# A change to a kernel

A Trainium2 kernel in raw Bass. Each change is traced through the code before it is run; then its result is given, and at the end why.

## The inputs

From the reference program:

~~~python
kernel_name = 'mk_xattn_ffn_d2_seqx_r8_659a2a'
~~~

The reference program's inputs, by name, type and shape:

~~~text
x: float32 [16, 56, 256]
ctx_2048: float32 [16, 1500, 256]
L0_xattn_Wq: float32 [256, 256]
L0_xattn_bq: float32 [256]
L0_xattn_Wkv: float32 [256, 512]
L0_xattn_bkv: float32 [512]
L0_xattn_Wp: float32 [256, 256]
L0_xattn_bp: float32 [256]
L0_ffn_gate_w: float32 [256, 32]
L0_ffn_wg: float32 [32, 256, 96]
L0_ffn_wu: float32 [32, 256, 96]
L0_ffn_wd: float32 [32, 96, 256]
L0_ffn_sg: float32 [256, 192]
L0_ffn_su: float32 [256, 192]
L0_ffn_sd: float32 [192, 256]
L1_xattn_decay: float32 []
L1_xattn_W_in: float32 [256, 256]
L1_xattn_b_in: float32 [256]
L1_xattn_W_out: float32 [256, 256]
L1_xattn_b_out: float32 [256]
L1_xattn_gamma: float32 [256]
L1_xattn_beta: float32 [256]
L1_ffn_router_w: float32 [8, 256]
L1_ffn_w1: float32 [8, 352, 256]
L1_ffn_w2: float32 [8, 256, 176]
~~~

## The kernel

This version passes the check below. Parts that the changes do not touch are left out, as marked.

~~~python
import math
from contextlib import ExitStack
import concourse.bass as bass
from concourse import mybir
BATCH, SEQ, DIM = 16, 56, 256
TOK = BATCH * SEQ
LCTX = 1500
NKEY = BATCH * LCTX
HEADS, HDIM = 16, 16
P = 128
NC = DIM // P
TT = 2 * SEQ
# ... lines 13 to 15 left out
KT = 125
GEN = 4
NGEN = NKEY // (KT * GEN)
# ... lines 19 to 23 left out
QB = P
NQB = TOK // QB
# ... lines 26 to 52 left out
QMAX = 127.0
EPS = 1e-5
LOG255 = math.log(255.0)
TINY = 1e-8
def build(nc, t):
# ... lines 58 to 62 left out
    def semaphore(name):
# ... lines 64 to 70 left out
    def two(name):
        return [semaphore(f"{name}{u}") for u in range(2)]
    def sbuf(st, name, shape, dt=f32):
        return st.enter_context(nc.sbuf_tensor(name, shape, dt))
    def psum(st, name, shape, dt=f32):
# ... lines 76 to 79 left out
    def dve_done(ins):
        ins.then_inc(dve_wrote, 1)
        dve.wait_ge(dve_wrote, 1).then_inc(dve_wrote, -1)
# ... lines 83 to 98 left out
    def bcast(vec, n):
        return vec.rearrange("(a n) -> a n", a=1).to_broadcast([n, vec.shape[0]])
    def halves_of(w):
        return w.rearrange("(c p) n -> p c n", p=P)
    ident = sbuf(ctx, "ident", [P, P])
    ident_b = sbuf(ctx, "ident_b", [P, P], bf16)
    resid = sbuf(ctx, "resid", [TT, NTT, DIM])
    v_scale = sbuf(ctx, "v_scale", [KT, DIM])
    summary = sbuf(ctx, "summary", [BATCH, DIM])
    v_inv = sbuf(ctx, "v_inv", [KT, DIM])
    v_amax = sbuf(ctx, "v_amax", [KT, DIM])
    av = sbuf(ctx, "av", [P, HALF])
    hT = sbuf(ctx, "hT", [P, NC, TOK])
    wp = sbuf(ctx, "wp", [P, NC, DIM])
    unit_max = sbuf(ctx, "unit_max", [QB, NQB, NCH * NPIECE])
# ... lines 114 to 127 left out
    sq = sbuf(key_st, "sq", [QB, NQB, HEADS])
    run_max = sbuf(key_st, "run_max", [QB, NQB])
    shift = sbuf(key_st, "shift", [QB, NQB])
    shift_parts = sbuf(key_st, "shift_parts", [QB, NQB, SROWS], bf16)
# ... lines 132 to 137 left out
    def constants():
        ident_ready, ident_b_ready = semaphore("ident_ready"), semaphore("ident_b_ready")
        def pool_program():
            pool_done(pool.memset(ident[:, :], 0.0))
            pool.affine_select(out=ident[:, :], in_=ident[:, :], compare_op=ALU.not_equal, fill=1.0, base=0,
                               pattern=[[-1, P]], channel_multiplier=1).then_inc(ident_ready, 1)
        def dve_program():
            dve.wait_ge(ident_ready, 1).then_inc(ident_ready, -1)
            dve.tensor_copy(ident_b[:, :], ident[:, :]).then_inc(ident_b_ready, 1)
# ... lines 147 to 155 left out
    class LayerNorm:
# ... lines 157 to 172 left out
        def normal(self, tiles):
            std = self.std[:, tiles[0]:tiles[-1] + 1]
            dve.wait_ge(self.std_ready, 1).then_inc(self.std_ready, -1)
            dve_done(dve.reciprocal(std, std))
            for i in tiles:
                last = dve.tensor_scalar(self.h[:, i, :], self.x[:, i, :], self.mv[:, i, 0:1], self.std[:, i:i + 1],
                                         ALU.subtract, ALU.mult)
# ... lines 180 to 188 left out
    def transpose_tokens(h, ps):
        for c in range(NC):
            for i in range(NTT):
                last = pe.transpose(ps[:, 2 * c + i // TPH, (i % TPH) * TT:(i % TPH + 1) * TT],
                                    h[:, i, c * P:(c + 1) * P], ident[0:TT, 0:TT])
        return last
    def copy_transposed(hT, ps):
        for c in range(NC):
            last = act.activation(hT[:, c, :].rearrange("p (b n) -> p b n", b=2), ps[:, 2 * c:2 * c + 2, 0:HALF], ACT.Copy)
# ... lines 198 to 239 left out
    def head_max(h1):
        dve_done(dve.tensor_reduce(run_max[:, :], unit_max[:, :, :], axis=AX.X, op=ALU.max))
        dve_done(dve.tensor_tensor(shift[:, :], run_max[:, :],
                                   sq[:, :, bass.ds(h1, 1)].rearrange("p b o -> p (b o)"), ALU.mult))
        dve_done(dve.tensor_scalar(shift[:, :], shift[:, :], -1.0, LOG255, ALU.mult, ALU.add))
# ... lines 245 to 252 left out
    def scaled_values(h, half):
# ... lines 254 to 256 left out
        pool_done(pool.tensor_tensor(part, part,
                                     v_inv[:, bass.ds(h * HDIM, HDIM)].rearrange("p (o d) -> p o d", o=1)
                                     .to_broadcast([KT, VTILES, HDIM]), ALU.mult))
# ... lines 260 to 265 left out
    def keys_and_values():
        st = ExitStack()
        home = e_home[:, :, :, :].rearrange("p s g n -> p (s g n)")
        cx = [home[:, u * NC * GK:(u + 1) * NC * GK].rearrange("p (c n) -> p c n", c=NC) for u in range(3)]
        lo = 3 * NC * GK
# ... lines 271 to 290 left out
        TB = HEADS * TBATCH // P
        PT = PARTS * HEADS * TBATCH
        t_home = sbuf(st, "t_home", [P, PT + PARTS * TB * KT], bf16)
        t_parts = [x.rearrange("p (r h t) -> p r h t", r=PARTS, h=HEADS) for x in (
            sbuf(st, "t_parts0", [KT, PT], bf16)[:, :], t_home[0:KT, 0:PT])]
        t_rows_sb = t_home[:, PT:].rearrange("p (r b k) -> p r b k", r=PARTS, k=KT)
        t_rest = sbuf(st, "t_rest", [KT, GEN, HEADS])
        GROUPS = NTT * HEADS
        q = t_home[0:TT, 0:2 * NTT * DIM].bitcast(f32)
        h = q.rearrange("p (t n) -> p t n", n=DIM)
        kh = k_home
        q_parts = kh[0:TT, 0:NTT * NROWS]
        lo = NTT * NROWS
        q_rows_sb = [kh[:, lo + u * TOK:lo + (u + 1) * TOK] for u in range(2)]
        lo += 2 * TOK
        wq = kh[:, lo:lo + 2 * NC * DIM].bitcast(f32).rearrange("p (c n) -> p c n", c=NC)
        lo += 2 * NC * DIM
        q_amax, q_sc = (kh[0:TT, lo + i * 2 * GROUPS:lo + (i + 1) * 2 * GROUPS].bitcast(f32) for i in range(2))
        q0_in = sbuf(st, "q0_in", [TT, NTT, PARTS, HDIM], bf16)
        norm = LayerNorm(st, resid, h, "q")
# ... lines 311 to 319 stand in the diff
        q0_turned = ps1[0].bitcast(bf16)[0:HROWS, 0:TOK]
        psp = ps_q[0:TT, :, :].rearrange("p b (i n) -> p (b i) n", n=DIM)
        wq_landed, h_ready, h_turned, hT_ready, q_ready, q_kept, sc_ready, sc_stored = (
            semaphore(n) for n in ("wq_landed", "hq_ready", "hq_turned", "hTq_ready", "q_ready", "q_kept",
                                   "q_sc_ready", "q_sc_stored"))
        q_stored = two("q_stored")
        ints_ready, qv_ready, qh_ready, qr_ready, qm_ready, ql_ready, q0_ready, q0_in_ready, q0_made = (
            semaphore(n) for n in ("q_ints_ready", "q_values_ready", "q_high_ready", "q_rest_ready", "q_mid_ready",
                                   "q_low_ready", "q0_ready", "q0_in_ready", "q0_made"))
        q_copied, qi_ready, qs_ready = (semaphore(n) for n in ("q_copied", "q_inverse_ready", "q_scaled_ready"))
        rows_kept, rows_used = semaphore("rows_kept"), semaphore("rows_used")
        chunk_stored, sq_landed, decay_landed = (semaphore(n) for n in ("chunk_stored", "sq_landed", "decay_landed"))
        v_amax_ready, v_turned, v_most_ready, v_all_ready, v_inv_ready, scales_ready, home_free = (
            semaphore(n) for n in ("v_amax_ready", "v_turned", "v_most_ready", "v_all_ready", "v_inv_ready",
                                   "scales_ready", "home_free"))
        s_full, s_free, t_copied, t_out = (semaphore(n) for n in ("s_full", "s_free", "t_copied", "t_out"))
        wkv_landed, bk_landed, bv_landed, bias_ready = (
            semaphore(n) for n in ("wkv_landed", "bk_landed", "bv_landed", "k_bias_ready"))
        cx_ld, cx_free = ([semaphore(f"{n}{u}") for u in range(3)] for n in ("cx_ld", "cx_free"))
        k_full, k_free, v_full, v_free = (semaphore(n) for n in ("k_full", "k_free", "v_full", "v_free"))
# ... lines 340 to 343 left out
        high_ready, rest_ready = semaphore("high_ready"), semaphore("rest_ready")
        mid_ready, low_ready = semaphore("mid_ready"), semaphore("low_ready")
        parts_free, rows_full, turn_free, rows_copied = (
            semaphore(n) for n in ("parts_free", "rows_full", "turn_free", "rows_copied"))
# ... lines 348 to 352 left out
        def per_group(x):
            return x.rearrange("p (g o) -> p g o", o=1).to_broadcast([TT, GROUPS, HDIM])
# ... lines 355 to 362 left out
        def per_head(x, count):
            return x.rearrange("p t (h o) -> p t h o", o=1).to_broadcast([KT, count, HEADS, HDIM])
# ... lines 365 to 367 left out
        def in_stage(n):
            return 0 <= n < NGEN
        def first_bank(n, b):
            if n < NGEN - 4:
                return ps1[(n * NQB + b) % 2]
            return (ps1[0], ps1[1], ps_k[0], ps_k[1])[((n - NGEN + 4) * NQB + b) % 4]
# ... lines 374 to 379 left out
        def sp_program():
# ... lines 381 to 391 left out
            for n in range(NGEN):
                sp.wait_ge(cx_free[n % 3], 1).then_inc(cx_free[n % 3], -1)
                if n + 3 < NGEN:
                    load_ctx(n + 3)
                if n % 2 == 1:
# ... lines 397 to 400 left out
                    if g == NGEN // 2 - 1:
# ... lines 402 to 413 left out
        def pe_program():
# ... lines 415 to 454 left out
            def pieces(n):
                def piece(b):
                    if not in_stage(n) or b >= NQB:
# ... lines 458 to 467 left out
            def project_queries():
                pe.wait_ge(wq_landed, 16).then_inc(wq_landed, -16)
                pe.wait_ge(hT_ready, 1).then_inc(hT_ready, -1)
                for i in range(NTT):
                    pe.matmul(psp[:, i, :], ones[:, 0:TT], bias[:, DIM:], start=True, stop=False)
                    for c in range(NC):
                        last = pe.matmul(psp[:, i, :], hT[:, c, i * TT:(i + 1) * TT], wq[:, c, :], start=False,
# ... lines 475 to 485 left out
                    pe.wait_ge(ql_ready, 1).then_inc(ql_ready, -1)
                ps = pst[turned.next()].rearrange("p b k -> p (b k)")
                pe.wait_ge(turn_free, 1).then_inc(turn_free, -1)
                for i in range(NTT):
                    last = pe.transpose(ps[:, i * TT:(i + 1) * TT], q_parts[:, i * NROWS + b * P:i * NROWS + (b + 1) * P],
                                        ident_b[0:TT, 0:TT])
                last.then_inc(rows_full, 1)
            pe.wait_ge(bias_ready, 1).then_inc(bias_ready, -1)
            pe.wait_ge(wkv_landed, 16).then_inc(wkv_landed, -16)
            def shift_rows():
                pe.wait_ge(shift_ready, 1).then_inc(shift_ready, -1)
                for i, lo in enumerate((0, 4)):
                    pe.wait_ge(s_free, 1).then_inc(s_free, -1)
                    for b in range(lo, min(lo + 4, NQB)):
                        last = pe.matmul(ps1[i][0:SROWS, (b - lo) * QB:(b - lo + 1) * QB], shift_parts[:, b, :],
                                         ident_b[:, :], start=True, stop=True, tile_position=(0, 0))
                    last.then_inc(shift_turned, 1)
            def turn_tops():
                pe.wait_ge(v_free, 2).then_inc(v_free, -2)
                pe.wait_ge(v_amax_ready, 1).then_inc(v_amax_ready, -1)
# ... lines 506 to 515 stand in the diff
                piece = pieces(n - 4)
                for p in range(2):
                    project(n, p, piece)
                    if n in QTURNS:
                        turn_queries(QTURNS.index(n) * 2 + p)
                    if scales_of(n, p) is not None:
                        turn_scales(*scales_of(n, p))
                    turn(n - 3, 2 * p, piece)
                    if (n, p) == (0, 1):
                        pe.wait_ge(h_ready, 1).then_inc(h_ready, -1)
                        transpose_tokens(h, ps_q).then_inc(h_turned, 1)
                    if (n, p) == (1, 0):
                        project_queries()
                    if (n, p) == (3, 0):
                        turn_first_queries()
            for n in range(NGEN - 3, NGEN):
                piece = pieces(n - 1)
                turn(n, 0, no_piece)
                for b in range(3):
                    piece(b)
                turn(n, 2, no_piece)
                for b in range(3, NQB):
                    piece(b)
# ... lines 539 to 545 stand in the diff
                piece(2 * r)
                piece(2 * r + 1)
                turn_scales(NBATCH - 1, r)
            piece(NQB - 1)
            shift_rows()
            pe.wait_ge(s_free, 4).then_inc(s_free, -4)
            pe.wait_ge(k_free, 2).then_inc(k_free, -2)
            pe.wait_ge(turn_free, 2).then_inc(turn_free, -2)
        def dve_program():
            def keys_of(m):
                return psk[m % 2][:, :, :].rearrange("p t (h d) -> p t h d", d=HDIM)
            def scale_wait():
                dve.wait_ge(scale_step, 1).then_inc(scale_step, -1)
            def quantised(m):
                n, p = divmod(m, 2)
                if p == 0:
                    dve.wait_ge(parts_free, 1).then_inc(parts_free, -1)
                made = dve.tensor_scalar(parts[n % 4][:, 2 * p:2 * p + 2, 0:DIM], scaled[m % 2][:, :, :], ROUND, ROUND,
                                         ALU.add, ALU.subtract)
                if p == 1:
                    made.then_inc(kr_ready, 1)
# ... lines 567 to 569 left out
            def maximum(n, b):
                if not in_stage(n):
                    return
                dve.wait_ge(s_full, 1).then_inc(s_full, -1)
                top = dve.tensor_reduce(unit_max[:, b, n:n + 1], first_bank(n, b)[:, 0:GK], axis=AX.X, op=ALU.max)
                if b < NQB - 1:
                    top.then_inc(s_free, 1)
                else:
                    dve_done(top)
                    dve.sem_inc(s_free, 1)
                    dve.sem_inc(rows_used, 1)
            def value_top(n, half):
                if half == 0:
                    dve.wait_ge(v_biased, 1).then_inc(v_biased, -1)
                lo, heads = n % 2 * GEN, slice(half * HEADS // 2, (half + 1) * HEADS // 2)
                vg = vb[n // 2 % 2][:, heads, lo:lo + GEN, :].rearrange("p h t d -> p h d t")
                top = v_tops[:, 1 + n % TOPS, half * P:(half + 1) * P].rearrange("p (h d) -> p h d", d=HDIM)
                dve.tensor_reduce(top, vg, axis=AX.X, op=ALU.max, apply_absolute_value=True).then_inc(top_done, 1)
            def value_seen(n, half):
                dve.wait_ge(top_done, 1).then_inc(top_done, -1)
                if n % TOPS == TOPS - 1:
                    cols = slice(half * P, (half + 1) * P)
                    lo, to = ((0, TOPS + 1), (1, 0))[n // TOPS % 2]
                    most = v_amax[:, cols] if n == NGEN - 1 else v_tops[:, to, cols]
                    tops = v_tops[:, lo:lo + TOPS + 1, cols]
                    dve_done(dve.tensor_reduce(most, tops.rearrange("p s c -> p c s"), axis=AX.X, op=ALU.max))
                if half == 1 and n % 2 == 1:
                    dve.sem_inc(v_seen, 1)
# ... lines 598 to 609 stand in the diff
                dve_done(dve.tensor_reduce(q_amax, q_groups(), axis=AX.X, op=ALU.max, apply_absolute_value=True))
                dve_done(dve.tensor_scalar(q_sc, q_amax, 1.0 / QMAX, TINY, ALU.mult, ALU.max))
                dve.sem_inc(sc_ready, 1)
                dve.reciprocal(q_amax, q_sc).then_inc(qi_ready, 1)
            def query_ints():
                dve.wait_ge(qs_ready, 1).then_inc(qs_ready, -1)
                dve_done(dve.tensor_scalar(q_part(0), q_groups(), ROUND, ROUND, ALU.add, ALU.subtract))
                dve.sem_inc(ints_ready, 2)
            dve.wait_ge(bk_landed, 32).then_inc(bk_landed, -32)
            dve_done(dve.tensor_copy(bias_part[0], bk))
            dve_done(dve.tensor_tensor(bias_rest, bk, bias_part[0], ALU.subtract))
            dve_done(dve.tensor_copy(bias_part[1], bias_rest))
            dve_done(dve.tensor_tensor(bias_part[2], bias_rest, bias_part[1], ALU.subtract))
            dve_done(dve.tensor_scalar(bias[:, :], bias_part[0], ident[0:PARTS, 0:1], None, ALU.mult))
            dve_done(dve.scalar_tensor_tensor(bias[:, :], bias_part[1], ident[0:PARTS, 1:2], bias[:, :],
                                              ALU.mult, ALU.add))
            dve_done(dve.memset(ones[:, :], 1.0))
            dve.scalar_tensor_tensor(bias[:, :], bias_part[2], ident[0:PARTS, 2:3], bias[:, :],
                                     ALU.mult, ALU.add).then_inc(bias_ready, 1)
            dve_done(dve.memset(v_tops[:, 0, :], 0.0))
# ... lines 630 to 633 left out
                dve.sem_inc(k1_free[u], 1)
                dve.sem_inc(k2_free[u], 1)
                dve.sem_inc(q1_free[u], 1)
                dve.sem_inc(q2_free[u], 1)
            dve.sem_inc(vr_free, 1)
            for m in range(2 * NGEN):
                n, p = divmod(m, 2)
                if m == 4:
                    query_scales()
                if m == 6:
                    query_ints()
                if m == 8:
                    dve.wait_ge(q0_made, 1).then_inc(q0_made, -1)
                    dve_done(dve.tensor_copy(q0[:, :], q0_turned))
                    dve.sem_inc(s_free, 1)
                    dve.sem_inc(q0_ready, 1)
                maximum(n - 4, 4 * p)
                if m > 0:
                    scaled_keys(m - 1)
                maximum(n - 4, 4 * p + 1)
# ... lines 654 to 679 stand in the diff
                if n == NGEN - 4:
                    for half in range(2):
                        value_top(NGEN - 1, half)
                        value_seen(NGEN - 1, half)
# ... lines 684 to 691 stand in the diff
            other_parts()
            for i, (lo, hi) in enumerate(((0, BANK), (BANK, TOK))):
                dve.wait_ge(shift_turned, 1).then_inc(shift_turned, -1)
                dve_done(dve.tensor_copy(q2[0][0:SROWS, lo:hi], ps1[i][0:SROWS, 0:hi - lo]))
                dve.sem_inc(s_free, 1)
            dve.sem_inc(q2_ready, 1)
            dve.wait_ge(parts_free, 4).then_inc(parts_free, -4)
        def pool_program():
            def scale_parts(n):
                batch, lo = divmod(n * GEN, TBATCH)
                high, mid, low = (t_parts[batch % 2][:, i, :, lo:lo + GEN].rearrange("p h t -> p t h")
                                  for i in range(PARTS))
                inv = k_inv[:, n * GEN:(n + 1) * GEN, :]
                pool_done(pool.tensor_copy(high, inv))
                pool_done(pool.tensor_tensor(t_rest[:, :, :], inv, high, ALU.subtract))
                pool_done(pool.tensor_copy(mid, t_rest[:, :, :]))
                pool_done(pool.tensor_tensor(low, t_rest[:, :, :], mid, ALU.subtract))
            def add_bias(n):
                pool.wait_ge(v_kept, 1).then_inc(v_kept, -1)
                lo = n % 2 * GEN
                x = vb[n // 2 % 2][:, :, lo:lo + GEN, :]
                added = pool.tensor_tensor(
                    x, x, bv[:, :].rearrange("p (h o d) -> p h o d", h=HEADS, o=1).to_broadcast([KT, HEADS, GEN, HDIM]),
                    ALU.add)
                if n % 2 == 0:
                    added.then_inc(v_biased, 1)
                else:
                    pool_done(added)
                    pool.sem_inc(v_biased, 1)
                    pool.sem_inc(v_ready, 1)
            def low_part(n):
                pool.wait_ge(mid_ready, 1).then_inc(mid_ready, -1)
                pool.tensor_tensor(part(2, n), by_head(rest[n % 2]), part(1, n), ALU.subtract).then_inc(low_ready, 1)
# ... lines 725 to 728 left out
            for n in range(NGEN):
                q4, r4 = by_head(kq[n % 2]), by_head(rest[n % 2])
                if n in (2, 3):
# ... lines 732 to 734 left out
                    made = pool.tensor_tensor(q_groups()[:, half, :], q_part(0)[:, half, :], per_group(q_sc)[:, half, :],
                                              ALU.mult)
                    if n == 3:
                        made.then_inc(qv_ready, 1)
                if n in (5, 6):
                    half = slice((n - 5) * GROUPS // 2, (n - 4) * GROUPS // 2)
                    if n == 5:
                        pool.wait_ge(qh_ready, 1).then_inc(qh_ready, -1)
                    made = pool.tensor_tensor(q_groups()[:, half, :], q_groups()[:, half, :], q_part(1)[:, half, :],
                                              ALU.subtract)
                    if n == 6:
                        made.then_inc(qr_ready, 1)
                if n in (8, 9):
                    half = slice((n - 8) * GROUPS // 2, (n - 7) * GROUPS // 2)
                    if n == 8:
                        pool.wait_ge(qm_ready, 1).then_inc(qm_ready, -1)
                    made = pool.tensor_tensor(q_part(3)[:, half, :], q_groups()[:, half, :], q_part(2)[:, half, :],
                                              ALU.subtract)
                    if n == 9:
                        made.then_inc(ql_ready, 1)
                if n == STORED - 4:
# ... lines 756 to 762 stand in the diff
                pool.wait_ge(kr_ready, 1).then_inc(kr_ready, -1)
                pool.tensor_tensor(q4, ints(n), per_head(tiles_of(k_scale, n, 0, GEN), GEN), ALU.mult)\
                    .then_inc(kq_ready, 1)
                if n > 0:
# ... lines 767 to 784 stand in the diff
                whole_values(vt0, half)
        def act_program():
            def keep_values(n, p):
                g = n // 2
                if n % 2 == 0 and p == 0 and g >= 2:
                    act.wait_ge(v_seen, 1).then_inc(v_seen, -1)
                    act.wait_ge(v_out[g % 2], 16).then_inc(v_out[g % 2], -16)
                act.wait_ge(v_full, 1).then_inc(v_full, -1)
                lo = n % 2 * GEN + 2 * p
                act.activation(vb[g % 2][:, :, lo:lo + 2, :],
                               psv[p][:, :, :].rearrange("p t (h d) -> p h t d", d=HDIM), ACT.Copy).then_inc(v_copied, 1)
            def values_kept(n, p):
                act.wait_ge(v_copied, 1).then_inc(v_copied, -1)
                act.sem_inc(v_free, 1)
                if p == 1:
                    act.sem_inc(v_kept, 1)
                    act.sem_inc(cx_free[n % 3], 1)
            def copy_rows(n, i):
                u = n % 2
                if i == 0 and n >= 2:
                    act.wait_ge(rows_out[u], 16).then_inc(rows_out[u], -16)
                    act.wait_ge(rows_used, 1).then_inc(rows_used, -1)
                act.wait_ge(rows_full, 1).then_inc(rows_full, -1)
                copied = act.activation(rows[u][:, :, i * KT:(i + 1) * KT], pst[copied_turns.next()][:, :, 0:KT], ACT.Copy)
# ... lines 809 to 816 left out
            def copy_scales(batch, r):
# ... lines 818 to 820 left out
                act.activation(t_rows_sb[:, r, :, :], pst[copied_turns.next()][:, 0:TB, 0:KT], ACT.Copy)\
# ... lines 822 to 827 left out
            def high_part(n):
                act.wait_ge(kq_ready, 1).then_inc(kq_ready, -1)
                act.activation(part(0, n), by_head(kq[n % 2]), ACT.Copy).then_inc(high_ready, 1)
            def mid_part(n):
                act.wait_ge(rest_ready, 1).then_inc(rest_ready, -1)
                act.activation(part(1, n), by_head(rest[n % 2]), ACT.Copy).then_inc(mid_ready, 1)
            v_copied = semaphore("v_copied")
            copied_turns = Count()
            def keep_queries():
                act.wait_ge(q_ready, 1).then_inc(q_ready, -1)
                for b in range(4):
                    kept = act.activation(h[:, 2 * b:2 * b + 2, :], psp[:, 2 * b:2 * b + 2, :], ACT.Copy,
# ... lines 840 to 844 left out
            def copy_queries(b):
# ... lines 846 to 849 left out
                act.activation(q_rows_sb[u], pst[copied_turns.next()].rearrange("p b k -> p (b k)")[:, 0:TOK], ACT.Copy)\
# ... lines 851 to 862 left out
            for n in range(NGEN + 4):
                if n == 3:
                    act.wait_ge(ints_ready, 1).then_inc(ints_ready, -1)
                    first = q_parts.rearrange("p (t x) -> p t x", t=NTT)[:, :, 0:HDIM]
                    for r in range(PARTS):
                        last = act.activation(q0_in[:, :, r, :], first, ACT.Copy)
                    last.then_inc(q0_in_ready, 1)
                if n == 5:
                    act.wait_ge(qv_ready, 1).then_inc(qv_ready, -1)
                    act.activation(q_part(1), q_groups(), ACT.Copy).then_inc(qh_ready, 1)
                if n == 8:
                    act.wait_ge(qr_ready, 1).then_inc(qr_ready, -1)
                    act.activation(q_part(2), q_groups(), ACT.Copy).then_inc(qm_ready, 1)
                if in_stage(n - 2) and n - 2 < NGEN - 1:
# ... lines 877 to 884 left out
                if in_stage(n):
                    values_kept(n, 0)
                if in_stage(n - 1):
                    high_part(n - 1)
                if n - 2 == NGEN - 1:
                    mid_part(n - 2)
                if n == 1:
                    keep_queries()
                if in_stage(n):
                    keep_values(n, 1)
                copy_others(n, 1)
                for i in range(2, 4) if in_stage(n - 3) else ():
                    copy_rows(n - 3, i)
                if n == 0:
                    act.wait_ge(h_turned, 1).then_inc(h_turned, -1)
                    copy_transposed(hT, ps_q).then_inc(hT_ready, 1)
                if n == QTURNS[-1] + 2:
                    for u in range(2):
                        act.wait_ge(q_stored[u], 16).then_inc(q_stored[u], -16)
                if in_stage(n):
# ... lines 905 to 910 stand in the diff
            act.activation(decay[:, :], decay[:, :], ACT.Sigmoid)
            act.activation(warm[:, :], ident[0:1, 0:1], ACT.Exp)
            act.wait_ge(t_out, 16 * SROWS).then_inc(t_out, -16 * SROWS)
            act.wait_ge(rows_used, 2).then_inc(rows_used, -2)
            act.wait_ge(v_seen, 2).then_inc(v_seen, -2)
            for u in range(2):
                act.wait_ge(rows_out[u], 16).then_inc(rows_out[u], -16)
        sp_program()
        pe_program()
        dve_program()
        pool_program()
        act_program()
        st.close()
    stage(keys_and_values)
    psA = psum(ctx, "ps_sweep1", [P, 4, BANK])
    LAST = (HEADS - 1) % (P // HDIM) * HDIM
    SPREAD = {(NCH - 2, 4): (0, 0), (NCH - 2, 12): (0, 1), (NCH - 1, 4): (1, 0), (NCH - 1, 12): (1, 1)}
    LAG = 5
    QUART = HALF // 2
    UNITS = NQB * NPIECE
# ... lines 931 to 937 left out
    def attention():
        st = ExitStack()
# ... lines 940 to 976 left out
        z_landed, raw_landed, raw_free, wp_landed, wp_last_landed, bp_landed = (
            semaphore(n) for n in ("z_landed", "raw_landed", "raw_free", "wp_landed", "wp_last_landed", "bp_landed"))
        z_ready, z_spread, scales_turned, wp_ready, wp_scaled, heads_ready = (
            semaphore(n) for n in ("z_ready", "z_spread", "scales_turned", "wp_ready", "wp_scaled", "heads_ready"))
        fold_ready, z_folded, av_folded, last_ready = (
            semaphore(n) for n in ("fold_ready", "z_folded", "av_folded", "last_ready"))
        e_ready, e_free, r_ready, e_odd, r_odd = (
            semaphore(n) for n in ("e_ready", "e_free", "r_ready", "e_odd", "r_odd"))
        ones_ready = semaphore("ones_ready")
        sums_done, av_ready, av_kept, av_stored = (
            semaphore(n) for n in ("sums_done", "av_ready", "av_kept", "av_stored"))
        bias_landed, w_landed = semaphore("bias_landed"), semaphore("w_landed")
        b_in_ready, x_sum_ready, mean_ready, proj_ready, summary_ready = (
            semaphore(n) for n in ("b_in_ready", "x_sum_ready", "mean_ready", "proj_ready", "summary_ready"))
# ... lines 991 to 1097 left out
        def pe_program():
# ... lines 1099 to 1123 left out
            def piece(n, y):
                j, at, b = n // UNITS, n % UNITS // NQB, n % NQB
# ... lines 1126 to 1135 left out
            def sums(i, u, part, head_end=False, shared=False):
# ... lines 1137 to 1161 left out
                elif part == 1:
# ... lines 1163 to 1170 left out
            def shift_rows(places):
                pe.wait_ge(shift_ready, 1).then_inc(shift_ready, -1)
                for lo in (0, 4):
                    ps = turn.next()
                    pe.wait_ge(s1_free, 1).then_inc(s1_free, -1)
                    for at in places:
                        for b in range(lo, min(lo + 4, NQB)):
# ... lines 1178 to 1187 left out
            def turn_scales():
                ps = turn.next()
                pe.wait_ge(s1_free, 1).then_inc(s1_free, -1)
                for c in range(NC):
                    last = pe.matmul(ps[:, c:c + 1], v_scale[0:1, c * P:(c + 1) * P], one[:, :], start=True, stop=True)
# ... lines 1193 to 1201 left out
            def project(tiles):
                for i in tiles:
# ... lines 1204 to 1206 left out
                    for c in range(NC):
                        rows = P if c == 0 else LAST
                        pe.matmul(psp[:, i, :], hT[0:rows, c, i * TT:(i + 1) * TT], wp[0:rows, c, :],
# ... lines 1210 to 1228 left out
            def head(h1, h2, finished, y, more):
                first, second = h1 is not None, h2 is not None
                def step_sums(i, u, head_start):
# ... lines 1232 to 1240 left out
                    elif not head_start or finished is not None:
                        sums(at + CT, 1 - u, 1 - i % 2, head_end=head_start and i == LAG - 1,
                             shared=not first and not head_start)
                def chunk(j, u, head_start, last):
# ... lines 1245 to 1267 left out
                    for i in range(CT) if first else ():
# ... lines 1269 to 1271 left out
                        for g in range(2):
                            if second:
# ... lines 1274 to 1276 left out
                                elif not head_start:
                                    exponentials(w + CT, 1 - g, 1 - u, 1 - y, False)
                                elif finished is not None:
# ... lines 1280 to 1327 left out
        def act_program():
# ... lines 1329 to 1340 left out
            def copy_sums():
                act.wait_ge(sums_done, 1).then_inc(sums_done, -1)
                act.wait_ge(av_stored, 128).then_inc(av_stored, -128)
                act.activation(av[:, :], psav[:, 0:HALF], ACT.Copy).then_inc(av_ready, 1)
# ... lines 1345 to 1357 left out
        def dve_program():
            turn = Turn()
            def piece(n, y):
                j, at, b = n // UNITS, n % UNITS // NQB, n % NQB
# ... lines 1362 to 1395 left out
            def weights():
                dve_done(dve.memset(ones_c[:, :], 1.0))
                dve_done(dve.tensor_scalar(keep[:, :], ones_c[:, :], decay[:, 0:1], None, ALU.mult))
                dve_done(dve.tensor_tensor_scan(weight[:, :], keep[:, :], ones_c[:, :], 0.0, ALU.mult, ALU.add))
                dve_done(dve.tensor_reduce(wsum[:, :], weight[:, :], axis=AX.X, op=ALU.add))
                dve_done(dve.tensor_copy(keep[:, :], weight[:, ::-1]))
            def rounded(i):
                dve.wait_ge(e_odd, 1).then_inc(e_odd, -1)
                dve.tensor_scalar(r[i % SLOTS][:, :, :], e[i % SLOTS][0:KT, :, :], 1.0, HALFWORD, ALU.mult, ALU.add)\
                   .then_inc(r_odd, 1)
            def weigh_context(b, c):
# ... lines 1407 to 1409 left out
                dve_done(dve.tensor_tensor_reduce(out=prod[:, :], in0=cb[u][:, c, :], in1=keep[:, :], scale=1.0,
                                                  scalar=0.0, op0=ALU.mult, op1=ALU.add,
# ... lines 1412 to 1418 left out
            def invert_part(i):
                part = z[:, i // 2, i % 2 * QUART:(i % 2 + 1) * QUART]
                dve_done(dve.reciprocal(part, part))
                if i == 3:
                    dve.sem_inc(z_ready, 1)
            def scale_projection():
# ... lines 1425 to 1427 left out
                for c in range(NC):
                    last = dve.tensor_tensor(wp[:, c, :], wp[:, c, :], ps[:, c:c + 1].to_broadcast([P, DIM]), ALU.mult)
# ... lines 1430 to 1437 left out
            def normalise(c, g):
# ... lines 1439 to 1441 left out
                dve_done(dve.tensor_tensor(hT[0:rows, c, g * HALF:(g + 1) * HALF], raw[0:rows, g, :], ps[0:rows, 0:HALF],
                                           ALU.mult))
# ... lines 1444 to 1446 left out
            def add_bias():
                dve.wait_ge(bp_landed, 16).then_inc(bp_landed, -16)
                dve_done(dve.tensor_tensor(resid[:, :, :], resid[:, :, :], bp[:, :].rearrange("p (o d) -> p o d", o=1)
                                           .to_broadcast([TT, NTT, DIM]), ALU.add))
            def kept_sums(j, i):
# ... lines 1452 to 1463 left out
                if (j, i) == (NCH - 1, CT - 8):
                    dve.wait_ge(bias_landed, 32).then_inc(bias_landed, -32)
                    dve.tensor_scalar(b_in[:, :], b_in[:, :], wsum[:, 0:1], None, ALU.mult).then_inc(b_in_ready, 1)
                if (j, i) == (NCH - 1, CT - 6):
                    add_bias()
            def last_head():
                dve.wait_ge(z_folded, 1).then_inc(z_folded, -1)
                dve_done(dve.reciprocal(attn_last[:, :], ps2[0][0:QUAD + HDIM, 0:HALF]))
                dve.wait_ge(av_folded, 1).then_inc(av_folded, -1)
                dve.tensor_tensor(attn_last[:, :], attn_last[:, :], ps2[1][0:QUAD + HDIM, 0:HALF], ALU.mult)\
# ... lines 1474 to 1513 left out
            for g in range(2):
                lo = g * QUAD
                dve.tensor_tensor(fold[:, g, :], ident[:, lo:lo + HDIM], ident[:, lo + 2 * QUAD:lo + 2 * QUAD + HDIM], ALU.add)
                lo += HDIM
                last = dve.tensor_tensor(fold_z[:, g, :], ident[:, lo:lo + 1].to_broadcast([P, HDIM]),
                                         ident[:, lo + 2 * QUAD:lo + 2 * QUAD + 1].to_broadcast([P, HDIM]), ALU.add)
# ... lines 1520 to 1522 left out
            for m in range(NC):
                last = dve.tensor_scalar(mean[:, m, :], ps1[0][:, m * BATCH:(m + 1) * BATCH], b_in[:, m:m + 1], 1.0 / LCTX,
                                         ALU.add, ALU.mult)
# ... lines 1526 to 1529 left out
        def pool_program():
            def rounded(i):
                pool.wait_ge(e_ready, 1).then_inc(e_ready, -1)
                pool.tensor_scalar(r[i % SLOTS][:, :, :], e[i % SLOTS][0:KT, :, :], 1.0, HALFWORD, ALU.mult, ALU.add)\
# ... lines 1534 to 1571 left out
    def turn_half(h, hT, ps, g):
        for c in range(NC):
            for i in range(TPH):
                last = pe.transpose(ps[:, 2 * g + c, i * TT:(i + 1) * TT], h[:, g * TPH + i, c * P:(c + 1) * P],
                                    ident[0:TT, 0:TT])
        return last
    def copy_half(hT, ps, g):
        for c in range(NC):
            last = act.activation(hT[:, c, g * HALF:(g + 1) * HALF], ps[:, 2 * g + c, 0:HALF], ACT.Copy)
        return last
    def project_half(hT, w, ps, g, width):
        to = routes(ps, g, width)
        for i in range(TPH):
            for c in range(NC):
                lo = g * HALF + i * TT
                last = pe.matmul(to[:, i, :], hT[:, c, lo:lo + TT], w[:, c, 0:width], start=(c == 0), stop=(c == NC - 1))
# ... lines 1588 to 1590 left out
    class Experts:
        def __init__(self, st, tag, n_exp, f, ffn):
# ... lines 1593 to 1599 left out
            (self.sel_ready, self.parts_ready, self.comb_turned, self.comb_ready, self.gate_full, self.w_full,
             self.up_full, self.gate_ready, self.w_read, self.hid_ready, self.dn_done) = (
                semaphore(n + tag) for n in ("sel_ready", "cparts_ready", "comb_turned", "comb_ready", "gate_full",
# ... lines 1603 to 1633 left out
        def copy_weights(self, g):
            act.wait_ge(self.comb_turned, 1).then_inc(self.comb_turned, -1)
            act.activation(self.combT[:, g * HALF:(g + 1) * HALF], self.ffn.ps_turn[0:self.rows, 0:HALF], ACT.Copy)\
               .then_inc(self.comb_ready, 1)
        def on_pe(self, hT, beside, used=None):
            ffn = self.ffn
            def inner(ps, x, n, g, lo):
                for c in range(NC):
                    at = c * 2 * P + lo
                    last = pe.matmul(ps[0:n, 0:HALF], ffn.gu_w[:, x, at:at + n], hT[:, c, g * HALF:(g + 1) * HALF],
# ... lines 1644 to 1692 left out
        def on_dve(self, beside):
            ffn, count = self.ffn, len(self.tiles)
            for h, x, n, g in self.steps():
                dve.wait_ge(self.gate_ready, 1).then_inc(self.gate_ready, -1)
                dve.wait_ge(self.w_full, 1).then_inc(self.w_full, -1)
                dve_done(dve.tensor_tensor(ffn.weighted[h % 2][0:n, :], ffn.ps_w[0:n, 0:HALF], ffn.gate[0:n, :], ALU.mult))
# ... lines 1699 to 1702 left out
                dve.tensor_tensor(ffn.hid[h % 2][0:n, :], ffn.ps_up[0:n, 0:HALF], ffn.weighted[h % 2][0:n, :], ALU.mult)\
# ... lines 1704 to 1739 left out
    def over_tokens(v, width):
        return v[:, :].rearrange("p (o d) -> p o d", o=1).to_broadcast([TT, TPH, width])
    def per_token(v, width):
        return v.rearrange("p (t o) -> p t o", o=1).to_broadcast([TT, TPH, width])
    class FirstBlock:
        def __init__(self, st, h, hT, ps, psb, experts):
            self.h, self.hT, self.ps, self.experts = h, hT, ps, experts
# ... lines 1747 to 1756 left out
        def on_pe(self, part, g):
            if part == 2:
                pe.wait_ge(self.h_ready, 1).then_inc(self.h_ready, -1)
                turn_half(self.h, self.hT, self.ps, g).then_inc(self.h_turned, 1)
            if part == 3:
# ... lines 1762 to 1764 left out
                project_half(self.hT, self.gw, self.ps, g, N_EXP0).then_inc(self.gated, 1)
            if part == 5:
                self.experts.turn_weights(g)
        def on_act(self, part, g):
            if part == 1:
                self.norm.on_act(range(g * TPH, (g + 1) * TPH))
            if part == 3:
                act.wait_ge(self.h_turned, 1).then_inc(self.h_turned, -1)
                copy_half(self.hT, self.ps, g).then_inc(self.hT_ready, 1)
# ... lines 1774 to 1781 left out
        def on_dve(self, part, g):
# ... lines 1783 to 1791 left out
            if part == 4:
                dve.wait_ge(self.score_ready, 1).then_inc(self.score_ready, -1)
                self.choose(self.score, self.mask, g)
                dve_done(dve.tensor_tensor(mask, mask, score[:, :, PAD0:], ALU.mult))
                dve_done(dve.tensor_reduce(total, mask, axis=AX.X, op=ALU.add))
            if part == 5:
                dve_done(dve.tensor_scalar(total, total, 1e-20, None, ALU.add))
                dve_done(dve.reciprocal(total, total))
                dve_done(dve.tensor_tensor(comb[:, :, 0:N_EXP0], mask, per_token(total, N_EXP0), ALU.mult))
# ... lines 1801 to 1804 left out
    class SecondBlock:
        def __init__(self, st, h, hT, ps, experts):
            self.h, self.hT, self.ps, self.experts = h, hT, ps, experts
# ... lines 1808 to 1820 left out
            (self.rw_landed, self.gb_landed, self.sel_ready, self.resid_ready, self.summed, self.h_ready, self.h_turned,
             self.hT_ready, self.routed, self.diff_ready, self.exp_ready) = (
                semaphore(n) for n in ("rw_landed", "gb_landed", "sel_ready", "resid_ready", "summed", "h1_ready",
                                       "h1_turned", "hT1_ready", "routed", "diff_ready", "exp_ready"))
        def on_pe(self, part, g):
# ... lines 1826 to 1833 left out
            if part == 7:
                pe.wait_ge(self.h_ready, 1).then_inc(self.h_ready, -1)
                turn_half(self.h, self.hT, self.ps, g).then_inc(self.h_turned, 1)
            if part == 8:
# ... lines 1838 to 1840 left out
                project_half(self.hT, self.rw, self.ps, g, N_EXP1).then_inc(self.routed, 1)
            if part == 10:
                self.experts.turn_weights(g)
        def on_act(self, part, g):
# ... lines 1845 to 1851 left out
            if part == 8:
                act.wait_ge(self.h_turned, 1).then_inc(self.h_turned, -1)
                copy_half(self.hT, self.ps, g).then_inc(self.hT_ready, 1)
# ... lines 1855 to 1860 left out
        def on_dve(self, part, g):
# ... lines 1862 to 1875 left out
            if part == 4:
# ... lines 1877 to 1879 left out
                dve_done(dve.tensor_tensor(h, h, over_tokens(self.gamma, DIM), ALU.mult))
# ... lines 1881 to 1890 left out
            if part == 9:
# ... lines 1892 to 1894 left out
                dve.tensor_tensor(diff, logit[:, :, PAD1:], self.top[:, of, PAD1:PAD1 + 1]
                                  .to_broadcast([TT, TPH, N_EXP1]), ALU.subtract).then_inc(self.diff_ready, 1)
            if part == 10:
                dve.wait_ge(self.exp_ready, 1).then_inc(self.exp_ready, -1)
                dve_done(dve.tensor_tensor(diff, diff, mask, ALU.mult))
                dve_done(dve.tensor_reduce(total, diff, axis=AX.X, op=ALU.add))
                dve_done(dve.reciprocal(total, total))
                dve_done(dve.tensor_tensor(self.experts.comb[:, of, :], diff, per_token(total, N_EXP1), ALU.mult))
                self.experts.split_weights(g)
    def epilogue():
        st = ExitStack()
# ... lines 1906 to 1911 left out
        one, two_ = FirstBlock(st, h, hT, ps, psb, first), SecondBlock(st, h, hT, ps, second)
# ... lines 1913 to 1936 left out
        def pe_program():
# ... lines 1938 to 1948 left out
            first.on_pe(hT, beside_first, tiles_used)
            second.on_pe(hT, beside_second)
# ... lines 1951 to 2034 left out
~~~

## The check

Each version is built for the chip and then run in the instruction-level simulator with its race detector on. The run must end, and the outputs must be finite and agree with the reference within bounds. A version can fail by a data race, a semaphore race, a deadlock, NaN or inf, wrong values, a read of memory that it has not written, or a refusal by the build. The simulator fills memory that was never written with NaN and refuses most reads of bytes that still belong to an earlier tile.

## Change 1, to the kernel above

~~~diff
--- before.py
+++ after.py
@@ -311,9 +311,9 @@
         ps_k = [psum(st, f"ps_k{i}", [P, BANK]) for i in range(2)]
         ps_v = [psum(st, f"ps_v{i}", [P, BANK]) for i in range(2)]
         psk, psv = ([x[0:KT, :].rearrange("p (t n) -> p t n", n=DIM) for x in banks] for banks in (ps_k, ps_v))
-        tops_turned, turned_tops = ps_v[0][:, 0:NC * KT].rearrange("p (c k) -> p c k", k=KT), ps_v[1][0:KT, 0:DIM]
+        tops_turned, spread_ways = ps_v[0][:, 0:NC * KT].rearrange("p (c k) -> p c k", k=KT), ps_v[1][0:KT, 0:2 * DIM]
         v_most = sbuf(st, "v_most", [P, NC])
-        v_wide = hT[:, :, 0:KT]
+        v_ways = sbuf(st, "v_ways", [P, 2, NC])
         ps_q = psum(st, "ps_q", [P, 4, BANK])
         pst = [ps_q[:, i, :].bitcast(bf16).rearrange("p (b k) -> p b k", k=P) for i in range(2)]
         ps1 = [ps_q[:, 2 + i, :] for i in range(2)]
@@ -506,10 +506,13 @@
                 for c in range(NC):
                     last = pe.transpose(tops_turned[:, c, :], v_amax[:, c * P:(c + 1) * P], ident[0:KT, 0:KT])
                 last.then_inc(v_turned, 1)
-            def spread_tops():
+            def spread_scales():
                 pe.wait_ge(v_most_ready, 1).then_inc(v_most_ready, -1)
-                for c in range(NC):
-                    last = pe.matmul(turned_tops[:, c * P:(c + 1) * P], v_wide[:, c, :], ident[:, :], start=True, stop=True)
+                for k in range(2):
+                    for c in range(NC):
+                        lo = k * DIM + c * P
+                        last = pe.matmul(spread_ways[:, lo:lo + P], v_ways[:, k, c:c + 1].to_broadcast([P, KT]),
+                                         ident[:, :], start=True, stop=True)
                 last.then_inc(v_all_ready, 1)
             no_piece = pieces(-1)
             for n in range(NGEN):
@@ -539,7 +542,7 @@
                 if n == NGEN - 2:
                     turn_tops()
                 if n == NGEN - 1:
-                    spread_tops()
+                    spread_scales()
             pe.wait_ge(scales_ready, 1).then_inc(scales_ready, -1)
             piece = pieces(NGEN - 1)
             for r in range(PARTS):
@@ -598,12 +601,8 @@
             def largest_values():
                 dve.wait_ge(v_turned, 1).then_inc(v_turned, -1)
                 dve_done(dve.tensor_reduce(v_most[:, :], tops_turned, axis=AX.X, op=ALU.max))
-                dve.tensor_copy(v_wide, v_most[:, :].rearrange("p (c o) -> p c o", o=1).to_broadcast([P, NC, KT]))\
-                   .then_inc(v_most_ready, 1)
-            def value_scales():
-                dve.wait_ge(v_all_ready, 1).then_inc(v_all_ready, -1)
-                dve_done(dve.tensor_scalar(v_scale[:, :], turned_tops, 1.0 / QMAX, TINY, ALU.mult, ALU.max))
-                dve.reciprocal(v_inv[:, :], v_scale[:, :]).then_inc(v_inv_ready, 1)
+                dve_done(dve.tensor_scalar(v_ways[:, 0, :], v_most[:, :], 1.0 / QMAX, TINY, ALU.mult, ALU.max))
+                dve.reciprocal(v_ways[:, 1, :], v_ways[:, 0, :]).then_inc(v_most_ready, 1)
             def query_scales():
                 dve.wait_ge(q_kept, 1).then_inc(q_kept, -1)
                 dve.sem_inc(s_free, 2)
@@ -654,26 +653,30 @@
                 dve.wait_ge(k_full, 1).then_inc(k_full, -1)
                 dve.tensor_reduce(amax[m % 2][:, :, :], keys_of(m), axis=AX.X, op=ALU.max, apply_absolute_value=True)\
                    .then_inc(scale_step, 1)
-                if n > 0:
+                if 0 < m < 2 * NGEN - 1:
                     value_top(n - 1, p)
                 scale = tiles_of(k_scale, n, 2 * p, 2)
                 scale_wait()
                 dve.tensor_scalar(scale, amax[m % 2][:, :, :], 1.0 / QMAX, TINY, ALU.mult, ALU.max).then_inc(scale_step, 1)
                 if m > 0:
                     quantised(m - 1)
-                maximum(n - 4, 4 * p + 2)
+                if m < 2 * NGEN - 1:
+                    maximum(n - 4, 4 * p + 2)
                 inv = k_inv[:, n * GEN + 2 * p:n * GEN + 2 * p + 2, :]
                 scale_wait()
                 dve.reciprocal(inv, scale).then_inc(scale_step, 1)
-                if n > 0:
+                if 0 < m < 2 * NGEN - 1:
                     value_seen(n - 1, p)
                 scale_wait()
                 dve.tensor_tensor(by_head(scaled[m % 2]), keys_of(m), per_head(inv, 2), ALU.mult).then_inc(x_done, 1)
                 if p == 0:
                     maximum(n - 4, 3)
+            maximum(NGEN - 5, NQB - 1)
             scaled_keys(2 * NGEN - 1)
             dve.sem_inc(s_free, 2)
             quantised(2 * NGEN - 1)
+            value_top(NGEN - 2, 1)
+            value_seen(NGEN - 2, 1)
             for n in range(NGEN - 4, NGEN):
                 for b in range(NQB):
                     maximum(n, b)
@@ -684,8 +687,6 @@
                     dve.sem_inc(v_amax_ready, 1)
                 elif n == NGEN - 3:
                     largest_values()
-                elif n == NGEN - 2:
-                    value_scales()
             dve.wait_ge(sq_landed, 16).then_inc(sq_landed, -16)
             head_max(0)
             high_part()
@@ -756,7 +757,8 @@
                     for u in range(2):
                         pool_done(pool.memset(k2[u][:, CK:], 0.0))
                         pool_done(pool.memset(k1[u][ROWS1:, CK:], 0.0))
-                add_bias(n)
+                if n < NGEN - 1:
+                    add_bias(n)
                 if n == 1:
                     pool.wait_ge(qi_ready, 1).then_inc(qi_ready, -1)
                     pool.tensor_tensor(q_groups(), q_groups(), per_group(q_amax), ALU.mult).then_inc(qs_ready, 1)
@@ -767,18 +769,22 @@
                     low_part(n - 1)
                 pool.wait_ge(high_ready, 1).then_inc(high_ready, -1)
                 left = pool.tensor_tensor(r4, q4, part(0, n), ALU.subtract)
-                if n < NGEN - 1:
+                if n < NGEN - 2:
                     left.then_inc(rest_ready, 1)
                     scale_parts(n)
+                elif n == NGEN - 2:
+                    left.then_inc(rest_ready, 1)
+                    add_bias(NGEN - 1)
                 else:
                     pool_done(left)
                     pool.sem_inc(rest_ready, 1)
+            scale_parts(NGEN - 2)
+            low_part(NGEN - 1)
+            scale_parts(NGEN - 1)
+            pool.sem_inc(scales_ready, 1)
             pool.wait_ge(home_free, 1).then_inc(home_free, -1)
             for i in range(SLOTS):
                 pool_done(pool.memset(e_home[3 * QUAD:, i, :, :], OFFSET))
-            low_part(NGEN - 1)
-            scale_parts(NGEN - 1)
-            pool.sem_inc(scales_ready, 1)
             pool.wait_ge(v_inv_ready, 1).then_inc(v_inv_ready, -1)
             for half in range(2):
                 scaled_values(0, half)
@@ -905,6 +911,9 @@
                     values_kept(n, 1)
                 if n == STORED:
                     act.sem_inc(chunk_stored, 1)
+            act.wait_ge(v_all_ready, 1).then_inc(v_all_ready, -1)
+            act.activation(v_inv[:, :], spread_ways[:, DIM:], ACT.Copy).then_inc(v_inv_ready, 1)
+            act.activation(v_scale[:, :], spread_ways[:, 0:DIM], ACT.Copy)
             for r in range(PARTS):
                 copy_scales(NBATCH - 1, r)
             act.wait_ge(decay_landed, 16).then_inc(decay_landed, -16)
~~~

### Trace

1. Hunks in order.
 - PSUM views: `spread_ways = ps_v[1][0:KT, 0:2 * DIM]` replaces the 256-column view. SBUF: `v_ways [P,2,NC]` replaces the alias `v_wide` on `hT`.
 - PE: `spread_scales` issues 4 matmuls instead of 2, and its call is renamed.
 - DVE: scale and reciprocal are made in `v_ways`; `value_scales` and its call are removed.
 - DVE m loop: at m=95 `value_top`, `value_seen` and `maximum(43, 6)` are skipped and re-issued after the loop.
 - Pool: `add_bias(47)` moves to the end of trip 46; `scale_parts(46)`, `low_part(47)`, `scale_parts(47)` and `scales_ready` precede the `home_free` wait.
 - ACT: waits `v_all_ready`, copies to `v_inv` (increments `v_inv_ready`) and to `v_scale`.

2. Constants: NKEY=24000, so NGEN=24000/500=48; TOK=896, NQB=7. The last m is 95 (n=47, p=1).

3. Shapes of the spread. Each matmul has K=128, M=KT=125, N=128, and `out[m, j] = sum_p v_ways[p,k,c] * ident[p,j] = v_ways[j,k,c]`. Columns are `k*256+c*128`, so k=0 fills 0..255 (scale) and k=1 fills 256..511 (inverse). ACT reads `spread_ways[:, DIM:]` into `v_inv` and `0:DIM` into `v_scale`, matching. 512 fp32 is exactly one 2 KiB bank. Four `start=True` groups share that bank: by the Trainium skill's PSUM page `first_mm` clears bits, not data, and each group is a single matmul on its own columns, so nothing is lost.

4. Is the stationary operand legal? It is SBUF fp32 with partitions in dim 0 and one free dim of step 0, count 125. The SBUF page describes an operand as a start address with step and count pairs; step 0 fits that encoding. The operand has 125 columns, within the 128 limit. The skill does not name a ban on step 0 here; some doubt stays about a builder check.

5. Who writes `v_ways` before PE reads it? `dve_done(dve.tensor_scalar(v_ways[:, 0, :], ...))` completes, then `dve.reciprocal(v_ways[:, 1, :], v_ways[:, 0, :]).then_inc(v_most_ready, 1)`; PE waits `v_most_ready`. Both halves are written. Max, /127, TINY and reciprocal are elementwise per channel, so doing them before the spread gives the same values. TINY keeps the inverse at most 1e8, finite.

6. Does `ps_v[1]` still hold values at the spread? `turn_tops` earlier takes `pe.wait_ge(v_free, 2)`, after both ACT copies. No printed later PE write goes to `ps_v`: the tail pieces use ps1 and ps_k, the turns use pst. ACT reads after `v_all_ready`. DVE reads of `ps_v[0]` ended before `v_most_ready`. No bank overlap.

7. `v_scale` is written by ACT with no increment; its printed reader is PE `turn_scales` in attention. Could it be unordered? The stage wrapper is left out. The neighbouring `act.activation(decay[:, :], decay[:, :], ACT.Sigmoid)` also carries no increment and is read by DVE in `weights`, so the stage boundary likely orders ACT writes against other engines. It covers `v_scale` and the final read of `ps_v[1]` too. No printed reader lies inside this stage.

8. DVE at m=95. The guard drops `maximum(43, 4*1+2)`, that is b=6; `maximum(NGEN-5, NQB-1)` is the same call, after `x_done` of m=95. Bank order: `first_bank(43,6)` is ps1[(301+6)%2]=ps1[1]. PE pieces of 44 use ps1[0], ps1[1], ps_k[0], ps_k[1]. `s_free` increments come as (43,5), (43,6), then `dve.sem_inc(s_free, 2)` after `scaled_keys(95)`. The moved maximum still precedes the +2, so each count frees the bank that its piece takes. Between old and new place DVE waits only on `scale_step`, its own semaphore, so the delay cannot close a cycle.

9. `value_top`/`value_seen`. m=94 runs (46,0) with the `v_biased` wait; (46,1) runs after the loop and half 1 waits nothing there. `top_done` stays at one inc, one wait. n=46 is even, so `v_seen` gets nothing; the fold over TOPS comes at n=47 in the tail, after (46,1) was waited. (46,1) reads tiles lo=0..3 of vb[1] while `add_bias(47)` writes tiles 4..7: disjoint.

10. Pool trip 46: can waiting for `v_kept` of 47 lock? ACT increments it at the end of trip 47. That trip needs `kq_ready` 46 (given in Pool trip 46), `rest_ready` 45, and PE turns of 44 with `low_ready` 44 (Pool trip 45). All precede the wait. PE `project(47,1)` leans on DVE m≤94, which needs `v_biased` 46, given at the start of trip 46. No cycle.

11. Can `v_biased` of 47 meet the wait for 46? Pool reaches `add_bias(47)` only after `kr_ready` 46, which DVE gives in `quantised(93)` at m=94, after `value_top(46,0)` took `v_biased`. Ordered. `v_kept` 47 follows `high_part(46)`, which needs Pool past its wait for `v_kept` 46. Ordered.

12. `low_ready` 47 no longer follows the `home_free` wait. Could it arrive before PE consumed 46? `low_part(47)` needs `mid_ready` 47, from ACT trip 49. The placement of the first two row copies in that trip is left out. The printed ACT trip 48 ends with `copy_rows(45, 2..3)`, and if `copy_rows(46, 0)` precedes `mid_part(47)`, as the special case `if n - 2 == NGEN - 1` after it suggests, PE has taken `low_ready` 46. The visible lines show no break, but this closes only partly.

13. Scale parts. Tiles 184 and 188 fall in the last batch, as `TB = HEADS * TBATCH // P` makes TBATCH a multiple of 8. Both are finished by `pool_done` before `pool.sem_inc(scales_ready, 1)`. Writing the parts of `scale_parts(46)` later only loosens any hazard with earlier turns. The `e_home` memset moves later, still behind `home_free`; it formerly ran before `low_part(47)` read `rest`, so `rest` is not under it.

14. ACT wait for `v_all_ready` ahead of `copy_scales`. PE issues the spread at tail trip 47 before waiting `scales_ready`. DVE reaches `largest_values` after maxima of 45, whose pieces PE issued in trip 46; `v_turned` comes from `turn_tops` in that same trip. ACT's row copies are all earlier in its stream. Pool then gets `v_inv_ready`. No cycle. The old DVE wait on `v_all_ready` is gone with `value_scales`, so the count is one inc, one wait.

15. Forecast: no certain fault found. The riskiest new access is Pool's read of `v_inv`, now written by ACT; `act.activation(v_inv[:, :], ...).then_inc(v_inv_ready, 1)` against `pool.wait_ge(v_inv_ready, 1)` closes it. Remaining doubt: the step-0 stationary operand, and the `low_ready` order at the tail. A pass is expected.

Verdict before the run: it passes the check (chance of passing: 82 in 100).

### Result

The version read memory that it had not written, or went out of bounds.

~~~text
RuntimeError: Attempt to read data for sbuf tensor vb1 (id: 35) accessed memory that's uninitialized
~~~

## Trying a fix

The message says that a read of the SBUF tensor `vb1` met bytes never written. The change widened `if n > 0:` to `if 0 < m < 2 * NGEN - 1:`. With `n, p = divmod(m, 2)`, m=1 gives n=0, p=1, so DVE now calls `value_top(-1, 1)`. There `vb[n // 2 % 2]` is `vb[-1 % 2]`, that is `vb[1]`, with `lo` = 4 and heads 8 to 15. Half 1 takes no `v_biased` wait, and `keep_values` first writes `vb[1]` at n=2. The same guard on `value_seen(-1, 1)` is wrong too: -1 % TOPS is TOPS-1, so it folds `v_tops` early and adds an uncounted `v_seen`. A repair must keep m=1 out and still skip m=95. Lower bound 1 at both guards does that; a guard inside the helpers would also serve, but the loop's bounds are the slip.

~~~diff
--- before.py
+++ after.py
@@ -654,5 +654,5 @@
                 dve.tensor_reduce(amax[m % 2][:, :, :], keys_of(m), axis=AX.X, op=ALU.max, apply_absolute_value=True)\
                    .then_inc(scale_step, 1)
-                if 0 < m < 2 * NGEN - 1:
+                if 1 < m < 2 * NGEN - 1:
                     value_top(n - 1, p)
                 scale = tiles_of(k_scale, n, 2 * p, 2)
@@ -666,5 +666,5 @@
                 scale_wait()
                 dve.reciprocal(inv, scale).then_inc(scale_step, 1)
-                if 0 < m < 2 * NGEN - 1:
+                if 1 < m < 2 * NGEN - 1:
                     value_seen(n - 1, p)
                 scale_wait()
~~~

The loop then takes m=2 to 94, which is (0,0) to (46,0), and the calls after it add (46,1). Each `top_done` increment has one wait, and `v_seen` gets its former count. No new access or tensor is added. The first fault stopped the run early, so the tail is untested: the `low_ready` order for 47, the step-0 stationary operand and `v_scale` written by ACT could still fail. A pass is more likely. Chance of passing: 83 in 100.

The patched version passed the check.

The run confirms that m=1 was the fault and that the tail passes in the simulator; the patched version was not run on a chip. The patch cures the fault: the two guards again start at m=2, and the skip at m=95 stays, with no overlap or part of the change given up. The hunk on `value_seen` was not tested alone, so the run does not prove its need. No other printed guard has this slip.

## Why change 1 failed

The rule that decides is index arithmetic in the code, together with the checker's refusal of unwritten bytes. Before the change `if n > 0:` kept the first trips out. The surplus call makes 25 increments of `v_seen` against 22 waits in `keep_values` plus a final 2. On a chip, leftover bytes would fold into running maxima of half the channels, likely giving wrong scales, with a surplus permit to overwrite `vb`.

The trace in hindsight. Step 1 described the DVE hunk only as skipping work at m=95, and step 9 took that reading over for `value_top` and `value_seen`. Step 8 stands, because the guard on `maximum` has no lower bound. No step ran m=1, although the loop's first trips were the place to start: `if n > 0:` is false for m=0 and m=1, `0 < m` for m=0 alone.

Step 9's "`top_done` stays at one inc, one wait" is true but hid the additional pair, and its `v_seen` account missed the surplus increment. Step 5 traced `v_ways` from `v_most` without asking whether `v_amax` was still sound.

Step 13 inferred that TBATCH is a multiple of 8 from `TB = HEADS * TBATCH // P`; floor division does not prove that. Step 4's doubt about the builder is removed, since the patched version keeps the step-0 operand. It also keeps the order of `low_ready` that step 12 left partly open, and the check found no race there.

To carry over. When a guard on a derived index such as n is rewritten on the loop counter m, evaluate old and new at every m near both ends; a Python index of -1 wraps silently through `%` and `//` into a real buffer.
